# A change to a kernel

A Trainium2 kernel in raw Bass. Each change is traced through the code before it is run; then its result is given, and at the end why.

## The reference

~~~python
import numpy as np
import jax
import jax.numpy as jnp
def _softmax(x, axis=-1):
    return jax.nn.softmax(x, axis=axis)
def _gelu(x):
    return jax.nn.gelu(x, approximate=True)
def _silu(x):
    return jax.nn.silu(x)
def _sigmoid(x):
    return jax.nn.sigmoid(x)
def _layernorm(x, axis=-1, eps=1e-05):
    m = jnp.mean(x, axis=axis, keepdims=True)
    v = jnp.var(x, axis=axis, keepdims=True)
    return (x - m) / jnp.sqrt(v + eps)
def _scatter_add(tgt, idx, src, axis=0):
    return tgt.at[idx].add(src)
def _segment_sum(src, seg, n):
    return jax.ops.segment_sum(src, seg, n)
kernel_name = 'mk_rec_standalone_d1_rec_r8_cd14e1'
def setup_inputs(seed: int=0):
    np.random.seed(seed)
    _w = jnp.asarray
    def _rec_inputs():
        import jax
        import jax.numpy as jnp
        _rk = jax.random.key(seed)
        r_F = -7.10856e-05 + 0.999911 * jax.random.normal(jax.random.fold_in(_rk, 1), (2048, 64, 128), jnp.float32)
        return r_F
    r_F = _rec_inputs()
    def _L0_rec_setup():
        import jax, jax.numpy as jnp
        import numpy as np
        B, NF, D = (1024, 64, 128)
        key = jax.random.key(seed)
        k1, k2, k3, k4 = jax.random.split(key, 4)
        F = jax.random.normal(k1, (B, NF, D), dtype=jnp.float32)
        W = jax.random.normal(k2, (NF, NF, D), dtype=jnp.float32) * 0.05
        K_w = jax.random.normal(k3, (D, D), dtype=jnp.float32) * (1.0 / np.sqrt(D))
        Q_w = jax.random.normal(k4, (D, D), dtype=jnp.float32) * (1.0 / np.sqrt(D))
        return {'F': F, 'W': W, 'K_w': K_w, 'Q_w': Q_w}
    _L0_rec_all = _L0_rec_setup()
    _L0_rec_in = {k: v for k, v in _L0_rec_all.items() if k in ('W', 'K_w', 'Q_w')}
    del _L0_rec_all
    return {'r_F': r_F, 'L0_rec_W': _L0_rec_in['W'], 'L0_rec_K_w': _L0_rec_in['K_w'], 'L0_rec_Q_w': _L0_rec_in['Q_w']}
def reference(r_F, L0_rec_W, L0_rec_K_w, L0_rec_Q_w):
    import jax
    import jax.numpy as jnp
    def _L0_rec_ref(F, W, K_w, Q_w):
        import jax, jax.numpy as jnp
        import numpy as np
        B, NF, D = (1024, 64, 128)
        Kf = jnp.einsum('bjd,ed->bje', F, K_w)
        S = jnp.einsum('bid,bjd->bij', F, Kf)
        out = jnp.einsum('bij,ijd->bid', S, W)
        out = out + jnp.einsum('bid,ed->bie', F, Q_w)
        return out
    y = _L0_rec_ref(r_F, L0_rec_W, L0_rec_K_w, L0_rec_Q_w)
    return y
_drawn_inputs = setup_inputs
def setup_inputs(seed=0):
    import zlib
    import numpy as np
    out = dict(_drawn_inputs(seed))
    spreads = {}
    factors = {}
    for name, (base, spread) in spreads.items():
        noise = np.random.default_rng([zlib.crc32(name.encode()), seed]).standard_normal(out[name].shape)
        drawn = base * np.exp(spread * noise) if base else spread * noise
        out[name] = jnp.asarray(drawn.astype(out[name].dtype))
    for name, factor in factors.items():
        out[name] = (out[name] * factor).astype(out[name].dtype)
    return out
~~~

## The kernel

This version passes the check below.

~~~python
from contextlib import ExitStack
import concourse.bass as bass
from concourse import mybir
F32 = mybir.dt.float32
F32R = mybir.dt.float32r
ALU = mybir.AluOpType
COPY = mybir.ActivationFunctionType.Copy
P = 128
D = 128
N = 64
B = 2048
TILES = B // P
UNITS = 8
UB = P // UNITS
TOK = UB * N
KP = UB // 2
HALF = N // 2
IR = HALF // UNITS
BANK = 512
CK = BANK // (2 * N)
CHUNKS = UNITS * TOK // BANK
FIRST = 4
FC = D + BANK
CUT = D + BANK // 2
PIECES = FIRST * TOK // BANK
PAIRS = UNITS // 2
RING = 6
SPLIT = 3
OBUF = 5
WARM = 7
LATE = 2
FILL = {1: 0, 2: 56}
FILL.update((t, 108) for t in range(3, TILES - 1))
FILL[TILES - 1] = 132
BOTH = [v for v in range(FIRST, TILES * UNITS) if v in (4, 5) or v >= UNITS and v % UNITS in (0, 4, 6)]
def build(nc, first, f_0, f_t, w, out):
    with ExitStack() as ctx:
        def sbuf(name, shape, dt=F32):
            return ctx.enter_context(nc.sbuf_tensor(name, shape, dt))
        def psum(name, shape):
            return ctx.enter_context(nc.psum_tensor(name, shape, F32))
        def sem(name):
            return ctx.enter_context(nc.semaphore(name))
        f_ring = sbuf("f_ring", [D, RING, 2, KP, 2, N])
        f_hi = sbuf("f_hi", [D, SPLIT, TOK], F32R)
        f_lo = sbuf("f_lo", [D, SPLIT, TOK], F32R)
        kf = sbuf("kf", [D, UNITS, KP, 2, N])
        s_t = sbuf("s_t", [P, HALF, P])
        w_sb = sbuf("w_sb", [P, HALF, D])
        q_out = sbuf("q_out", [D, 2, N, P])
        o_sb = sbuf("o_sb", [D, OBUF, IR, 2, P])
        raw = o_sb[:, 0:2, :, :, :].rearrange("d o x s b -> d (o x s b)")
        k_raw, q_raw = raw[:, 0:D], raw[:, FC:FC + D]
        f_raw = [raw[:, D:FC], raw[:, FC + D:2 * FC]]
        k_hi = sbuf("k_hi", [D, D], F32R)
        k_lo = sbuf("k_lo", [D, D], F32R)
        q_hi = sbuf("q_hi", [D, D], F32R)
        q_lo = sbuf("q_lo", [D, D], F32R)
        zeros = f_hi[:, 2, 0:P]
        ps = psum("ps", [P, 8, BANK])
        first_in = [sem(f"first_in{n}") for n in range(4)]
        f_first = [sem(f"f_first{n}") for n in range(PIECES)]
        f_in = [sem(f"f_in{n}") for n in range(RING)]
        w_in = sem("w_in")
        o_stored = [sem(f"o_stored{n}") for n in range(OBUF)]
        zeros_done = sem("zeros_done")
        khi_done, klo_done = sem("khi_done"), sem("klo_done")
        qhi_done, qlo_done = sem("qhi_done"), sem("qlo_done")
        fhi_first, fhi_dve, flo_first = sem("fhi_first"), sem("fhi_dve"), sem("flo_first")
        fhi_done, flo_done = sem("fhi_done"), sem("flo_done")
        k_done, kf_copied = sem("k_done"), sem("kf_copied")
        q_done, q_copied = sem("q_done"), sem("q_copied")
        s_done, s_copied, s_copied_act = sem("s_done"), sem("s_copied"), sem("s_copied_act")
        o_done, out_done = sem("o_done"), sem("out_done")
        o_half, out_half = sem("o_half"), sem("out_half")
        def row_bank(t, k):
            return [0, 6, 4, 0, 2, 6, 4, 0][k] if t == TILES - 1 else 2 * k % 8
        def stored(slot, n):
            last = (TILES - 1) * UNITS
            return sum(16 if b >= last else 32 for b in range(slot, n, OBUF))
        def q_bank(c):
            late = c - (TILES * CHUNKS - LATE)
            return ps[:, 4 + late if late >= 0 else (2 * c + 1) % 8, :]
        def wait(eng, semaphore, count):
            if count > 0:
                eng.wait_ge(semaphore, count)
        def f_cols(c):
            return f_ring[:, c // 4, c // 2 % 2, c % 2 * CK:(c % 2 + 1) * CK, :, :].rearrange("d k h i -> d (k h i)")
        def half_cols(h):
            return slice(h * (BANK // 2), (h + 1) * (BANK // 2))
        def piece_cols(c):
            return slice(c % 2 * BANK, (c % 2 + 1) * BANK)
        def f_unit(v):
            return f_ring[:, v // 2 % RING, v % 2, :, :, :].rearrange("d k h i -> d (k h i)")
        def f_loads(v):
            return v // 2 // RING + (1 if v // 2 % RING >= 2 else 0)
        def scores_of(p):
            return ps[:, 2 * p:2 * p + 2, :].rearrange("p e (k s m) -> p s m (e k)", k=KP, s=2)
        def same_cols(p):
            return slice(2 * p * KP, 2 * (p + 1) * KP)
        def cross_cols(p):
            return slice(N + 2 * p * KP, N + 2 * (p + 1) * KP)
        def scores_of_unit(e):
            return ps[:, e, :].rearrange("p (k s m) -> p s m k", k=KP, s=2)
        def same_unit(e):
            return slice(e * KP, (e + 1) * KP)
        def cross_unit(e):
            return slice(N + e * KP, N + (e + 1) * KP)
        lower, upper = slice(0, N), slice(N, P)
        block = ctx.enter_context(nc.Block())
        @block.sync
        def _(sp):
            def load_first(c):
                sp.dma_start(f_cols(c), f_0[c, :, :]).then_inc(f_first[c], 16)
            def load_f(p):
                sp.dma_start(f_ring[:, p % RING, :, :, :, :].rearrange("d u k h i -> d (u k h i)"),
                             f_t[p, :, :]).then_inc(f_in[p % RING], 16)
            def store(t, k):
                n = t * UNITS + k
                sp.wait_ge(out_done, n + 1)
                src = o_sb[:, n % OBUF, :, :, :].rearrange("d x s b -> d (x s b)")
                if t == TILES - 1:
                    sp.dma_start(out[t, k, :, :], src).then_inc(o_stored[n % OBUF], 16)
                    return
                for part in (slice(0, D // 2), slice(D // 2, D)):
                    sp.dma_start(out[t, k, part, :], src[part, :]).then_inc(o_stored[n % OBUF], 16)
            sp.dma_start(raw[:, 0:CUT], first[:, 0:CUT]).then_inc(first_in[0], 16)
            sp.dma_start(raw[:, FC + CUT:2 * FC], first[:, FC + CUT:2 * FC]).then_inc(first_in[3], 16)
            for c in range(2, PIECES):
                load_first(c)
            load_first(0)
            load_first(1)
            for p in range(2, RING):
                load_f(p)
            sp.dma_start(w_sb[:, :, :].rearrange("j m d -> j (m d)"), w).then_inc(w_in, 16)
            for t in range(TILES):
                if t >= 1:
                    for k in range(4, UNITS):
                        store(t - 1, k)
                if t < TILES - 1:
                    for k in range(4):
                        store(t, k)
            t = TILES - 1
            slot = t * UNITS % OBUF
            half = o_sb[:, slot, :, :, :].rearrange("d (h x) s b -> d h (x s b)", h=2)
            sp.wait_ge(out_half, 1)
            sp.dma_start(out[t, 0, :, 0:IR * P], half[:, 0, :]).then_inc(o_stored[slot], 16)
            sp.wait_ge(out_done, t * UNITS + 1)
            sp.dma_start(out[t, 0, :, IR * P:2 * IR * P], half[:, 1, :]).then_inc(o_stored[slot], 16)
            for k in range(1, UNITS):
                store(t, k)
            for n in range(OBUF):
                sp.wait_ge(o_stored[n], stored(n, TILES * UNITS) + (16 if n == slot else 0))
        @block.scalar
        def _(act):
            def split_first(c):
                act.wait_ge(f_first[c], 16)
                wait(act, q_done, 2 * (c // 2 - SPLIT) + 2)
                nc.scalar.activation(f_hi[:, c // 2 % SPLIT, piece_cols(c)], f_cols(c), COPY).then_inc(fhi_first, 1)
            def split_f(v):
                if v >= TILES * UNITS:
                    return
                act.wait_ge(f_in[v // 2 % RING], 16 * f_loads(v))
                act.wait_ge(q_done, 2 * (v - SPLIT) + 2)
                nc.scalar.activation(f_hi[:, v % SPLIT, :], f_unit(v), COPY).then_inc(fhi_done, 1)
            def copy_kf(t, c):
                act.wait_ge(k_done, t * CHUNKS + c + 1)
                nc.scalar.activation(kf[:, c // 2, c % 2 * CK:(c % 2 + 1) * CK, :, :].rearrange("d k h i -> d (k h i)"),
                                     ps[:, 2 * c % 8, :], COPY).then_inc(kf_copied, 1)
            def copy_q(t, c):
                act.wait_ge(q_done, t * CHUNKS + c + 1)
                if c == 0:
                    wait(act, out_done, (t - 1) * UNITS)
                at = c * CK
                nc.scalar.activation(
                    q_out[:, t % 2, :, :].rearrange("d i (h b) -> d i h b", h=2)[:, :, :, at:at + CK],
                    q_bank(t * CHUNKS + c).rearrange("d (k h i) -> d i h k", k=CK, h=2),
                    COPY).then_inc(q_copied, 1)
            def copy_s(t, p):
                act.wait_ge(s_done, t * UNITS + 2 * p + 2)
                src, same, cross = scores_of(p), same_cols(p), cross_cols(p)
                nc.scalar.activation(s_t[:, :, same], src[:, 0, :, :], COPY)
                nc.scalar.activation(s_t[upper, :, cross], src[lower, 1, :, :], COPY)
                nc.scalar.activation(s_t[lower, :, cross], src[upper, 1, :, :], COPY).then_inc(s_copied_act, 1)
            def load_next(t, j):
                p = t * PAIRS + j + RING
                if p < TILES * PAIRS:
                    act.wait_ge(s_done, t * UNITS + 2 * j + 2)
                    act.dma_start(f_ring[:, p % RING, :, :, :, :].rearrange("d u k h i -> d (u k h i)"),
                                  f_t[p, :, :]).then_inc(f_in[p % RING], 16)
            act.dma_start(raw[:, CUT:FC], first[:, CUT:FC]).then_inc(first_in[1], 16)
            act.dma_start(raw[:, FC:FC + CUT], first[:, FC:FC + CUT]).then_inc(first_in[2], 16)
            act.wait_ge(first_in[0], 16)
            nc.scalar.activation(k_hi[:, :], k_raw, COPY).then_inc(khi_done, 1)
            act.wait_ge(first_in[1], 16)
            nc.scalar.activation(f_hi[:, 0, half_cols(1)], f_raw[0][:, half_cols(1)], COPY).then_inc(fhi_first, 1)
            act.wait_ge(first_in[2], 16)
            nc.scalar.activation(q_hi[:, :], q_raw, COPY).then_inc(qhi_done, 1)
            act.wait_ge(first_in[3], 16)
            nc.scalar.activation(f_hi[:, 0, piece_cols(1)], f_raw[1], COPY).then_inc(fhi_first, 1)
            copy_kf(0, 0)
            copy_q(0, 0)
            split_first(3)
            copy_kf(0, 1)
            copy_q(0, 1)
            copy_kf(0, 2)
            split_first(5)
            copy_q(0, 2)
            copy_kf(0, 3)
            copy_q(0, 3)
            split_first(7)
            for c in range(4, CHUNKS):
                copy_kf(0, c)
                copy_q(0, c)
                if c == 7:
                    split_f(6)
                if c == 9:
                    split_f(7)
                if c == 13:
                    split_f(9)
            split_f(10)
            for t in range(1, TILES):
                copy_s(t - 1, 1)
                copy_s(t - 1, 3)
                load_next(t - 1, 0)
                for c in range(CHUNKS):
                    copy_kf(t, c)
                    if t < TILES - 1 or c < CHUNKS - LATE:
                        copy_q(t, c)
                    if c in (3, 7, 11):
                        load_next(t - 1, c // 4 + 1)
                    if c % 4 == 1:
                        split_f(t * UNITS + 3 + c // 2)
                split_f((t + 1) * UNITS + 2)
            t, e = TILES - 1, UNITS - 1
            copy_s(t, 1)
            copy_s(t, 2)
            act.wait_ge(s_done, t * UNITS + e + 1)
            src, same, cross = scores_of_unit(e), same_unit(e), cross_unit(e)
            nc.scalar.activation(s_t[:, :, same], src[:, 0, :, :], COPY)
            nc.scalar.activation(s_t[upper, :, cross], src[lower, 1, :, :], COPY)
            nc.scalar.activation(s_t[lower, :, cross], src[upper, 1, :, :], COPY).then_inc(s_copied_act, 1)
            for c in range(CHUNKS - LATE, CHUNKS):
                copy_q(t, c)
        @block.vector
        def _(dve):
            def low_half(h):
                nc.vector.tensor_tensor(f_lo[:, 0, half_cols(h)], f_raw[0][:, half_cols(h)], f_hi[:, 0, half_cols(h)].bitcast(F32),
                                        ALU.subtract).then_inc(flo_first, 1)
            def low_piece(c):
                slot, cols = c // 2 % SPLIT, piece_cols(c)
                nc.vector.tensor_tensor(f_lo[:, slot, cols], f_raw[1] if c == 1 else f_cols(c), f_hi[:, slot, cols].bitcast(F32),
                                        ALU.subtract).then_inc(flo_first, 1)
            def low_first(c):
                dve.wait_ge(fhi_first, (c + 3) // 2)
                low_piece(c)
            def both_first(c):
                dve.wait_ge(f_first[c], 16)
                wait(dve, q_done, 2 * (c // 2 - SPLIT) + 2)
                if c == 4:
                    dve.wait_ge(k_done, 1)
                nc.vector.tensor_copy(f_hi[:, c // 2 % SPLIT, piece_cols(c)], f_cols(c)).then_inc(fhi_dve, 1)
                dve.wait_ge(fhi_dve, c // 2 + 1)
                low_piece(c)
            def low_unit(v):
                nc.vector.tensor_tensor(f_lo[:, v % SPLIT, :], f_unit(v), f_hi[:, v % SPLIT, :].bitcast(F32),
                                        ALU.subtract).then_inc(flo_done, 1)
            def low_f(v):
                if v >= TILES * UNITS:
                    return
                dve.wait_ge(fhi_done, sum(1 for x in range(FIRST, v + 1) if x not in BOTH))
                low_unit(v)
            def both_f(v):
                if v >= TILES * UNITS:
                    return
                dve.wait_ge(f_in[v // 2 % RING], 16 * f_loads(v))
                dve.wait_ge(q_done, 2 * (v - SPLIT) + 2)
                nc.vector.tensor_copy(f_hi[:, v % SPLIT, :], f_unit(v)).then_inc(fhi_dve, 1)
                dve.wait_ge(fhi_dve, 4 + sum(1 for x in BOTH if x <= v))
                low_unit(v)
            def copy_s(t, p):
                dve.wait_ge(s_done, t * UNITS + 2 * p + 2)
                src, same, cross = scores_of(p), same_cols(p), cross_cols(p)
                nc.vector.tensor_copy(s_t[:, :, same], src[:, 0, :, :])
                nc.vector.tensor_copy(s_t[upper, :, cross], src[lower, 1, :, :])
                nc.vector.tensor_copy(s_t[lower, :, cross], src[upper, 1, :, :]).then_inc(s_copied, 1)
            def sum_out(t, k):
                n = t * UNITS + k
                dve.wait_ge(o_done, n + 1)
                if k == 0:
                    dve.wait_ge(q_copied, (t + 1) * CHUNKS)
                again = 16 if n - OBUF == (TILES - 1) * UNITS else 0
                wait(dve, o_stored[n % OBUF], stored(n % OBUF, n) + again)
                bank = row_bank(t, k)
                nc.vector.tensor_tensor(
                    o_sb[:, n % OBUF, :, :, :].rearrange("d x s b -> d s x b"),
                    ps[:, bank:bank + 2, :].rearrange("d s (x b) -> d s x b", x=IR),
                    q_out[:, t % 2, :, :].rearrange("d (s m) b -> d s m b", s=2)[:, :, k * IR:(k + 1) * IR, :],
                    ALU.add).then_inc(out_done, 1)
            def half_sum(half):
                t = TILES - 1
                m = half * (IR // 2)
                return nc.vector.tensor_tensor(
                    o_sb[:, t * UNITS % OBUF, m:m + IR // 2, :, :].rearrange("d x s b -> d s x b"),
                    ps[:, 2 * half:2 * half + 2, 0:BANK // 2].rearrange("d s (x b) -> d s x b", x=IR // 2),
                    q_out[:, t % 2, :, :].rearrange("d (s m) b -> d s m b", s=2)[:, :, m:m + IR // 2, :],
                    ALU.add)
            nc.vector.memset(zeros.bitcast(F32), 0.0).then_inc(zeros_done, 1)
            dve.wait_ge(first_in[0], 16)
            nc.vector.tensor_copy(f_hi[:, 0, half_cols(0)], f_raw[0][:, half_cols(0)]).then_inc(fhi_dve, 1)
            dve.wait_ge(fhi_dve, 1)
            low_half(0)
            dve.wait_ge(khi_done, 1)
            nc.vector.tensor_tensor(k_lo[:, :], k_raw, k_hi[:, :].bitcast(F32),
                                    ALU.subtract).then_inc(klo_done, 1)
            dve.wait_ge(fhi_first, 1)
            low_half(1)
            dve.wait_ge(qhi_done, 1)
            nc.vector.tensor_tensor(q_lo[:, :], q_raw, q_hi[:, :].bitcast(F32),
                                    ALU.subtract).then_inc(qlo_done, 1)
            low_first(1)
            for c in range(2, PIECES, 2):
                both_first(c)
                low_first(c + 1)
            both_f(4)
            both_f(5)
            low_f(6)
            low_f(7)
            both_f(8)
            low_f(9)
            for t in range(TILES - 1):
                v = (t + 1) * UNITS
                copy_s(t, 0)
                low_f(v + 2)
                copy_s(t, 2)
                low_f(v + 3)
                both_f(v + 4)
                low_f(v + 5)
                both_f(v + 6)
                low_f(v + 7)
                both_f(v + 8)
                low_f(v + 9)
                for k in range(UNITS):
                    sum_out(t, k)
            t = TILES - 1
            copy_s(t, 0)
            e = UNITS - 2
            dve.wait_ge(s_done, t * UNITS + e + 1)
            src, same, cross = scores_of_unit(e), same_unit(e), cross_unit(e)
            nc.vector.tensor_copy(s_t[:, :, same], src[:, 0, :, :])
            nc.vector.tensor_copy(s_t[upper, :, cross], src[lower, 1, :, :])
            nc.vector.tensor_copy(s_t[lower, :, cross], src[upper, 1, :, :]).then_inc(s_copied, 1)
            n = t * UNITS
            dve.wait_ge(o_half, 1)
            dve.wait_ge(q_copied, TILES * CHUNKS)
            dve.wait_ge(o_stored[n % OBUF], stored(n % OBUF, n))
            half_sum(0).then_inc(out_half, 1)
            dve.wait_ge(o_done, n + 1)
            half_sum(1).then_inc(out_done, 1)
            for k in range(1, UNITS):
                sum_out(t, k)
        @block.tensor
        def _(pe):
            def three(dst, w_hi, w_lo, hi, lo):
                nc.tensor.matmul(dst, w_hi[:, :], hi, start=True, stop=False)
                nc.tensor.matmul(dst, w_hi[:, :], lo, start=False, stop=False)
                return nc.tensor.matmul(dst, w_lo[:, :], hi, start=False, stop=True)
            def k_product(c):
                three(ps[:, 2 * c % 8, :], k_hi, k_lo, f_hi[:, c // 2 % SPLIT, piece_cols(c)],
                      f_lo[:, c // 2 % SPLIT, piece_cols(c)]).then_inc(k_done, 1)
            def q_product(c):
                three(q_bank(c), q_hi, q_lo, f_hi[:, c // 2 % SPLIT, piece_cols(c)],
                      f_lo[:, c // 2 % SPLIT, piece_cols(c)]).then_inc(q_done, 1)
            def k_halves():
                pe.wait_ge(khi_done, 1)
                for h in range(2):
                    dst, cols = ps[:, 0, half_cols(h)], half_cols(h)
                    pe.wait_ge(fhi_first if h else fhi_dve, 1)
                    nc.tensor.matmul(dst, k_hi[:, :], f_hi[:, 0, cols], start=True, stop=False)
                    pe.wait_ge(flo_first, h + 1)
                    nc.tensor.matmul(dst, k_hi[:, :], f_lo[:, 0, cols], start=False, stop=False)
                    pe.wait_ge(klo_done, 1)
                    ins = nc.tensor.matmul(dst, k_lo[:, :], f_hi[:, 0, cols], start=False, stop=True)
                ins.then_inc(k_done, 1)
            def project(t):
                for c in range(CHUNKS):
                    n = t * CHUNKS + c
                    if n == 0:
                        k_halves()
                        pe.wait_ge(qlo_done, 1)
                        q_product(n)
                        continue
                    if n < PIECES:
                        pe.wait_ge(flo_first, n + 2)
                    elif n % 2 == 0:
                        pe.wait_ge(flo_done, n // 2 - FIRST + 1)
                    if c >= 4:
                        pe.wait_ge(kf_copied, n - 3)
                    elif t >= 1:
                        pe.wait_ge(s_copied_act if c % 2 else s_copied, (t - 1) * 2 + c // 2 + 1)
                    k_product(n)
                    if c >= 4:
                        pe.wait_ge(q_copied, n - 3)
                    if t < TILES - 1 or c < CHUNKS - LATE:
                        q_product(n)
                    if t >= 1:
                        for x in range(FILL[t] * c // CHUNKS, FILL[t] * (c + 1) // CHUNKS):
                            pe.wait_ge(zeros_done, 1)
            def scores(t, e):
                v = t * UNITS + e
                for k in range(KP):
                    for h in range(2):
                        rows = f_ring[:, v // 2 % RING, v % 2, k, h, :].rearrange("d (s m) -> d s m", s=2)
                        if h:
                            rows = rows[:, ::-1, :]
                        ins = nc.tensor.matmul(ps[h * N:(h + 1) * N, e, k * N:(k + 1) * N],
                                               kf[:, e, k, h, :], rows, start=True, stop=True)
                ins.then_inc(s_done, 1)
            def scores_tile(t):
                for e in range(UNITS):
                    if t == 0:
                        pe.wait_ge(kf_copied, max(2 * e + 2, 13 + e // 2))
                        if e % 2:
                            pe.wait_ge(q_copied, 13 + e // 2)
                        if e == 0:
                            for c in range(2):
                                pe.wait_ge(f_first[c], 16)
                    elif e % 2 == 0:
                        pe.wait_ge(out_done, (t - 1) * UNITS + 5 + e // 2)
                    scores(t, e)
            def row_block(t, k):
                bank = row_bank(t, k)
                split = t == TILES - 1 and k == 0
                for x in range(IR):
                    m = k * IR + x
                    at, col = (bank + 2 * (x // 2), x % 2 * P) if split else (bank, x * P)
                    for s in range(2):
                        half = slice(s * N, (s + 1) * N)
                        cols = s_t[half, m, :].rearrange("p (h b) -> p h b", h=2)
                        if s:
                            cols = cols[:, ::-1, :]
                        ins = nc.tensor.matmul(ps[:, at + s, col:col + P], w_sb[half, m, :], cols,
                                               start=True, stop=True)
                    if split and x == IR // 2 - 1:
                        ins.then_inc(o_half, 1)
                ins.then_inc(o_done, 1)
            def rows_tile(t):
                if t == 0:
                    pe.wait_ge(w_in, 16)
                if t == TILES - 1:
                    pe.wait_ge(s_copied_act, 2 * t + 2)
                    for c in range(CHUNKS - LATE, CHUNKS):
                        q_product(t * CHUNKS + c)
                    pe.wait_ge(s_copied, 2 * t + 2)
                    pe.wait_ge(s_copied_act, 2 * t + 3)
                for k in range(UNITS):
                    if t == TILES - 1 and k >= 3:
                        pe.wait_ge(out_half if k == 3 else out_done, 1 if k == 3 else t * UNITS + k - 3)
                    elif k >= 4:
                        pe.wait_ge(out_done, t * UNITS + k - 3)
                    elif t < TILES - 1:
                        pe.wait_ge(kf_copied, (t + 1) * CHUNKS + 13 + k)
                        pe.wait_ge(q_copied, min((t + 1) * CHUNKS + 13 + k, TILES * CHUNKS - LATE))
                    elif k == 2:
                        pe.wait_ge(q_copied, TILES * CHUNKS)
                    row_block(t, k)
            pe.wait_ge(zeros_done, 1)
            for n in range(WARM):
                nc.tensor.matmul(ps[:, 0, :], zeros, zeros.unsqueeze(1).broadcast_to([D, BANK // P, P]), start=True, stop=True)
            project(0)
            for t in range(TILES):
                scores_tile(t)
                if t < TILES - 1:
                    project(t + 1)
                rows_tile(t)
def kernel(r_F, L0_rec_W, L0_rec_K_w, L0_rec_Q_w):
    import numpy as np
    import concourse.bacc as bacc
    from concourse.bass_utils import run_bass_kernel_spmd
    f = np.asarray(r_F).reshape(B // (2 * UB), 2 * TOK, D)
    k_t, q_t = np.asarray(L0_rec_K_w).T, np.asarray(L0_rec_Q_w).T
    arrays = {
        "first": np.concatenate([k_t, f[0, 0:BANK].T, q_t, f[0, BANK:2 * BANK].T], 1),
        "f_0": np.ascontiguousarray(f[:2].reshape(PIECES, BANK, D).transpose(0, 2, 1)),
        "f_t": np.ascontiguousarray(f.transpose(0, 2, 1)),
        "w": np.ascontiguousarray(np.asarray(L0_rec_W).reshape(2, HALF, N, D).transpose(0, 2, 1, 3)).reshape(P, HALF * D),
    }
    nc = bacc.Bacc("TRN2", target_bir_lowering=False, num_devices=1, dynamic_dma_scratch_size=1024)
    args = [nc.dram_tensor(n, a.shape, F32, kind="ExternalInput").ap() for n, a in arrays.items()]
    out = nc.dram_tensor("out", (TILES, UNITS, D, 2 * IR * P), F32, kind="ExternalOutput").ap()
    build(nc, *args, out)
    r = run_bass_kernel_spmd(nc, [arrays], core_ids=[0])
    o = np.asarray(r.results[0]["out"]).reshape(TILES, UNITS, D, IR, 2, 2, N)
    return np.ascontiguousarray(o.transpose(0, 6, 5, 4, 1, 3, 2)).reshape(B, N, D)
~~~

## The check

Each version is built for the chip and then run in the instruction-level simulator with its race detector on. The run must end, and the outputs must be finite and agree with the reference within bounds. A version can fail by a data race, a semaphore race, a deadlock, NaN or inf, wrong values, a read of memory that it has not written, or a refusal by the build. The simulator fills memory that was never written with NaN and refuses most reads of bytes that still belong to an earlier tile.

## Change 1, to the kernel above

~~~diff
--- before.py
+++ after.py
@@ -29,6 +29,7 @@
 OBUF = 5
 WARM = 7
 LATE = 2
+HALVES = 1
 FILL = {1: 0, 2: 56}
 FILL.update((t, 108) for t in range(3, TILES - 1))
 FILL[TILES - 1] = 132
@@ -73,11 +74,9 @@
         s_done, s_copied, s_copied_act = sem("s_done"), sem("s_copied"), sem("s_copied_act")
         o_done, out_done = sem("o_done"), sem("out_done")
         o_half, out_half = sem("o_half"), sem("out_half")
+        q_copied_dve = sem("q_copied_dve")
         def row_bank(t, k):
             return [0, 6, 4, 0, 2, 6, 4, 0][k] if t == TILES - 1 else 2 * k % 8
-        def stored(slot, n):
-            last = (TILES - 1) * UNITS
-            return sum(16 if b >= last else 32 for b in range(slot, n, OBUF))
         def q_bank(c):
             late = c - (TILES * CHUNKS - LATE)
             return ps[:, 4 + late if late >= 0 else (2 * c + 1) % 8, :]
@@ -118,12 +117,8 @@
             def store(t, k):
                 n = t * UNITS + k
                 sp.wait_ge(out_done, n + 1)
-                src = o_sb[:, n % OBUF, :, :, :].rearrange("d x s b -> d (x s b)")
-                if t == TILES - 1:
-                    sp.dma_start(out[t, k, :, :], src).then_inc(o_stored[n % OBUF], 16)
-                    return
-                for part in (slice(0, D // 2), slice(D // 2, D)):
-                    sp.dma_start(out[t, k, part, :], src[part, :]).then_inc(o_stored[n % OBUF], 16)
+                sp.dma_start(out[t, k, :, :],
+                             o_sb[:, n % OBUF, :, :, :].rearrange("d x s b -> d (x s b)")).then_inc(o_stored[n % OBUF], 16)
             sp.dma_start(raw[:, 0:CUT], first[:, 0:CUT]).then_inc(first_in[0], 16)
             sp.dma_start(raw[:, FC + CUT:2 * FC], first[:, FC + CUT:2 * FC]).then_inc(first_in[3], 16)
             for c in range(2, PIECES):
@@ -141,16 +136,19 @@
                     for k in range(4):
                         store(t, k)
             t = TILES - 1
-            slot = t * UNITS % OBUF
-            half = o_sb[:, slot, :, :, :].rearrange("d (h x) s b -> d h (x s b)", h=2)
-            sp.wait_ge(out_half, 1)
-            sp.dma_start(out[t, 0, :, 0:IR * P], half[:, 0, :]).then_inc(o_stored[slot], 16)
-            sp.wait_ge(out_done, t * UNITS + 1)
-            sp.dma_start(out[t, 0, :, IR * P:2 * IR * P], half[:, 1, :]).then_inc(o_stored[slot], 16)
-            for k in range(1, UNITS):
+            for k in range(HALVES):
+                slot = (t * UNITS + k) % OBUF
+                half = o_sb[:, slot, :, :, :].rearrange("d (h x) s b -> d h (x s b)", h=2)
+                sp.wait_ge(out_half, k + 1)
+                sp.dma_start(out[t, k, :, 0:IR * P], half[:, 0, :]).then_inc(o_stored[slot], 16)
+                sp.wait_ge(out_done, t * UNITS + k + 1)
+                sp.dma_start(out[t, k, :, IR * P:2 * IR * P], half[:, 1, :]).then_inc(o_stored[slot], 16)
+            for k in range(HALVES, UNITS):
                 store(t, k)
             for n in range(OBUF):
-                sp.wait_ge(o_stored[n], stored(n, TILES * UNITS) + (16 if n == slot else 0))
+                in_halves = [k for k in range(HALVES) if (t * UNITS + k) % OBUF == n]
+                uses = len(range(n, TILES * UNITS, OBUF)) + len(in_halves)
+                sp.wait_ge(o_stored[n], 16 * uses)
         @block.scalar
         def _(act):
             def split_first(c):
@@ -240,8 +238,15 @@
             nc.scalar.activation(s_t[:, :, same], src[:, 0, :, :], COPY)
             nc.scalar.activation(s_t[upper, :, cross], src[lower, 1, :, :], COPY)
             nc.scalar.activation(s_t[lower, :, cross], src[upper, 1, :, :], COPY).then_inc(s_copied_act, 1)
-            for c in range(CHUNKS - LATE, CHUNKS):
-                copy_q(t, c)
+            copy_q(t, CHUNKS - 2)
+            act.wait_ge(q_copied_dve, 1)
+            at = P // 2 - CK
+            for s in range(2):
+                rows = slice(s * HALF + IR, (s + 1) * HALF)
+                ins = nc.scalar.activation(
+                    q_out[:, t % 2, :, :].rearrange("d i (h b) -> d i h b", h=2)[:, rows, :, at:at + CK],
+                    q_bank(TILES * CHUNKS - 1).rearrange("d (k h i) -> d i h k", k=CK, h=2)[:, rows, :, :], COPY)
+            ins.then_inc(q_copied, 1)
         @block.vector
         def _(dve):
             def low_half(h):
@@ -289,21 +294,22 @@
                 dve.wait_ge(o_done, n + 1)
                 if k == 0:
                     dve.wait_ge(q_copied, (t + 1) * CHUNKS)
-                again = 16 if n - OBUF == (TILES - 1) * UNITS else 0
-                wait(dve, o_stored[n % OBUF], stored(n % OBUF, n) + again)
+                again = 1 if 0 <= n - OBUF - (TILES - 1) * UNITS < HALVES else 0
+                wait(dve, o_stored[n % OBUF], (n // OBUF + again) * 16)
                 bank = row_bank(t, k)
                 nc.vector.tensor_tensor(
                     o_sb[:, n % OBUF, :, :, :].rearrange("d x s b -> d s x b"),
                     ps[:, bank:bank + 2, :].rearrange("d s (x b) -> d s x b", x=IR),
                     q_out[:, t % 2, :, :].rearrange("d (s m) b -> d s m b", s=2)[:, :, k * IR:(k + 1) * IR, :],
                     ALU.add).then_inc(out_done, 1)
-            def half_sum(half):
+            def half_sum(k, half):
                 t = TILES - 1
                 m = half * (IR // 2)
+                bank, col = (2 * half, 0) if k == 0 else (row_bank(t, k), half * (BANK // 2))
                 return nc.vector.tensor_tensor(
-                    o_sb[:, t * UNITS % OBUF, m:m + IR // 2, :, :].rearrange("d x s b -> d s x b"),
-                    ps[:, 2 * half:2 * half + 2, 0:BANK // 2].rearrange("d s (x b) -> d s x b", x=IR // 2),
-                    q_out[:, t % 2, :, :].rearrange("d (s m) b -> d s m b", s=2)[:, :, m:m + IR // 2, :],
+                    o_sb[:, (t * UNITS + k) % OBUF, m:m + IR // 2, :, :].rearrange("d x s b -> d s x b"),
+                    ps[:, bank:bank + 2, col:col + BANK // 2].rearrange("d s (x b) -> d s x b", x=IR // 2),
+                    q_out[:, t % 2, :, :].rearrange("d (s m) b -> d s m b", s=2)[:, :, k * IR + m:k * IR + m + IR // 2, :],
                     ALU.add)
             nc.vector.memset(zeros.bitcast(F32), 0.0).then_inc(zeros_done, 1)
             dve.wait_ge(first_in[0], 16)
@@ -350,14 +356,33 @@
             nc.vector.tensor_copy(s_t[:, :, same], src[:, 0, :, :])
             nc.vector.tensor_copy(s_t[upper, :, cross], src[lower, 1, :, :])
             nc.vector.tensor_copy(s_t[lower, :, cross], src[upper, 1, :, :]).then_inc(s_copied, 1)
-            n = t * UNITS
-            dve.wait_ge(o_half, 1)
-            dve.wait_ge(q_copied, TILES * CHUNKS)
-            dve.wait_ge(o_stored[n % OBUF], stored(n % OBUF, n))
-            half_sum(0).then_inc(out_half, 1)
-            dve.wait_ge(o_done, n + 1)
-            half_sum(1).then_inc(out_done, 1)
-            for k in range(1, UNITS):
+            dve.wait_ge(q_done, TILES * CHUNKS)
+            at = P // 2 - CK
+            for s in range(2):
+                rows = slice(s * HALF, s * HALF + IR)
+                ins = nc.vector.tensor_copy(
+                    q_out[:, t % 2, :, :].rearrange("d i (h b) -> d i h b", h=2)[:, rows, :, at:at + CK],
+                    q_bank(TILES * CHUNKS - 1).rearrange("d (k h i) -> d i h k", k=CK, h=2)[:, rows, :, :])
+            ins.then_inc(q_copied_dve, 1)
+            for k in range(HALVES):
+                n = t * UNITS + k
+                if k == 0:
+                    dve.wait_ge(o_half, 1)
+                    dve.wait_ge(q_copied, TILES * CHUNKS - 1)
+                    dve.wait_ge(q_copied_dve, 1)
+                else:
+                    dve.wait_ge(o_done, n + 1)
+                if k == 1:
+                    dve.wait_ge(q_copied, TILES * CHUNKS)
+                again = 1 if 0 <= k - OBUF < HALVES else 0
+                dve.wait_ge(o_stored[n % OBUF], (n // OBUF + again) * 16)
+                half_sum(k, 0).then_inc(out_half, 1)
+                if k == 0:
+                    dve.wait_ge(o_done, n + 1)
+                half_sum(k, 1).then_inc(out_done, 1)
+            if HALVES == 1:
+                dve.wait_ge(q_copied, TILES * CHUNKS)
+            for k in range(HALVES, UNITS):
                 sum_out(t, k)
         @block.tensor
         def _(pe):
@@ -463,6 +488,7 @@
                         pe.wait_ge(q_copied, min((t + 1) * CHUNKS + 13 + k, TILES * CHUNKS - LATE))
                     elif k == 2:
                         pe.wait_ge(q_copied, TILES * CHUNKS)
+                        pe.wait_ge(q_copied_dve, 1)
                     row_block(t, k)
             pe.wait_ge(zeros_done, 1)
             for n in range(WARM):
~~~

### Trace

Step 1, the diff in order.
- `HALVES = 1`, a new constant.
- New semaphore `q_copied_dve`; `stored` is deleted.
- `store` issues one DMA per block (16 on `o_stored`) where tiles 0..14 used two (32).
- The SP tail becomes a loop over `HALVES`; the final `o_stored` counts are recomputed.
- ACT tail: `copy_q(t, 14)` stays whole; chunk 15 is copied for rows 4..31 and 36..63 only, after `q_copied_dve`.
- `sum_out`: new `o_stored` count. `half_sum` takes `k` and selects bank and column.
- DVE tail: waits `q_done`, copies rows 0..3 and 32..35 of chunk 15, then runs the half sums with split waits.
- PE: one more wait before `row_block(15, 2)`.

Step 2, names. `stored` had three uses: `sum_out`, the half-sum wait and the SP final wait. All three are rewritten, so no dangling name remains. `slot` is now local to the SP loop. `half_sum(k, half)` is called only as `half_sum(k, 0)` and `half_sum(k, 1)`. One semaphore joins roughly fifty; the Trainium skill's overview gives 256 per core. SBUF is unchanged.

Step 3, `o_stored` arithmetic. Does `(n // OBUF + again) * 16` equal the increments of all earlier users of the slot?
- n=3: 0, and `wait` skips it.
- n=5: 1*16; block 0 has stored once. Correct.
- n=67: slot 2, 13*16; users 2, 7, .., 62 are 13 blocks. Correct.
- n=120: slot 0, `half` wait 24*16; users 0, 5, .., 115 are 24. `again` there tests `0 <= k - OBUF`, -5, so 0. Correct.
- n=125: `n - OBUF - 120` = 0, so `again` = 1 and the wait is 26*16; 24 whole stores plus two halves give 26. Correct.
- n=126: 126-5-120 = 1, not below 1; slot 1, 25*16; users 1..121 are 25. Correct.

SP end: slot 0 has `len(range(0,128,5))` = 26 plus 1, so 27*16 = 24+2+1 stores. Slot 3 has 25, and 3, 8, .., 123 are 25. The totals match.

Could different DMAs meet one wait? The skill's DMA page says an intermediate value of a shared semaphore says nothing when two DMAs are in flight. Block n's store follows `out_done >= n+1`, and that sum waited for every earlier store of its slot, so one DMA per slot is in flight. The exception is the two halves of block 120, and no wait sits between their counts: only 26*16 and 27*16 follow. No mixed count is waited on.

Step 4, the store shape. `out[t, k, :, :]` is [128, 1024]; the source `d x s b` is 4*2*128 = 1024. The halves cover columns 0..511 and 512..1023, as before.

Step 5, when bank 5 gets chunk 255. `q_bank(254)` is bank 4 and `q_bank(255)` bank 5. PE waits `s_copied_act >= 32`: two ACT copies for each of tiles 0..14 make 30, plus `copy_s(15,1)` and `copy_s(15,2)`. The latter read banks 4 and 5, so both are free. PE issues both products, each raising `q_done`, to 255 and 256. In `project(15)` `q_product` stops at c=13, so 256 is reached only by chunk 255.

Step 6, bank conflicts. DVE reads bank 5 after `dve.wait_ge(q_done, TILES * CHUNKS)`. Meanwhile ACT may read bank 7 (unit 7) or bank 4 (chunk 254), and PE may write banks 0..3 (k=0) or 6,7 (k=1). PE reaches those only after `s_copied >= 32` and `s_copied_act >= 33`, so the unit 6 and 7 scores are read out. ACT touches bank 5 only after `act.wait_ge(q_copied_dve, 1)`, so DVE and ACT are kept apart there. That wait also carries ACT past `q_done` 256, which ACT does not name itself. PE writes banks 4 and 5 for k=2 after `q_copied >= 256` and `q_copied_dve >= 1`, so both readers are closed. Later, DVE reads banks 0..3 while ACT is on bank 5. All different banks.

Step 7, shapes and columns of the partial copies. `at = P // 2 - CK` = 60, equal to 15*4. The destination view is [128, 64, 2, 64] cut to [128, 4, 2, 4] on DVE and [128, 28, 2, 4] on ACT. The source `(k h i) -> i h k` is [128, 64, 2, 4] cut by the same rows. DVE rows are 0..3 and 32..35; ACT rows are 4..31 and 36..63. Together that is 64 rows with no overlap. One fp32 PSUM input on each is legal for both engines.

Step 8, does each sum see finished `q_out`? Block k uses i = s*32 + 4k .. +3. For k=0 these are exactly DVE's rows. Before `half_sum(0,0)`, DVE waits `q_copied >= 255` and `q_copied_dve >= 1`. `q_copied` rises only on ACT, in order; 255 means chunks 0..254 are in, and `q_copied_dve` covers chunk 255, including the same-engine read after write, which the skill's Vector page says needs a semaphore. Only the second of the two DVE copies increments; queue order on DVE is strict FIFO and the first precedes it, with the waited-on final copy behind it. The ACT pair follows the same form, with `ins.then_inc(q_copied, 1)` on the later one. For k>=1, `if HALVES == 1: dve.wait_ge(q_copied, TILES * CHUNKS)` stands before the loop, so 256 is met.

Concurrent with the half sums, ACT writes rows 4..31 and 36..63, disjoint from the rows being read. Concurrent with DVE's copy, ACT may write columns 56..59 and 120..123 for chunk 254; DVE writes 60..63 and 124..127. Disjoint bytes.

Step 9, DVE's new write into `q_out[:, 1]` against old users. The last readers were `sum_out(13, k)`, on DVE itself. Order to this point also runs through PE: `scores_tile` waits on `out_done` beyond tile 13's sums before the products behind `q_done` 256. ACT's older writes of tile 13 were awaited by `sum_out(13,0)` through `q_copied`. Ordered.

Step 10, `half_sum`. For k=0, `bank, col = (2 * half, 0)`: banks 0,1 then 2,3, columns 0..255, the placement `row_block` uses in its split. Output rows m = 0..1 and 2..3 of slot 0; q rows `k * IR + m` equal m. The alternative branch never runs with `HALVES` 1.

Step 11, can the tail lock? DVE now stops at `q_done` 256 before any half sum. PE reaches that product needing `s_copied_act` 32, which ACT gives before its unit 7 copy; that copy needs `s_done` 128, already issued by PE. DVE's unit 6 copy (`s_copied` 32) precedes its stop, so PE's later waits are met. ACT waits `q_copied_dve`, which DVE raises without needing ACT's remaining work. DVE then needs `o_half`; PE gives it in k=0 with no wait on the new copies. PE k=2 needs ACT's 256, then proceeds. k=3 waits `out_half` 1, k=4 `out_done` 121; block 125 waits for SP's halves, which SP issues on `out_half` and `out_done`. No cycle.

Step 12, weighing. Every hunk closes. The riskiest new access is DVE's read of bank 5 beside ACT's read of it and PE's k=2 overwrite; `act.wait_ge(q_copied_dve, 1)` and `pe.wait_ge(q_copied_dve, 1)` close it. The forecast is that the version passes.

Verdict before the run: it passes the check (chance of passing: 95 in 100).

### Result

The version passed the check.

## Why change 1 passed

A near version failed with a data race:

~~~text
PsumBankConflict: PSUM bank conflict (core 0): Activation READ(ps) and the earlier DVE READ(ps) both use PSUM bank 5, partitions 0-31, and nothing orders them: the earlier instruction is DVE instruction #405 and engine Activation is only synchronized with DVE instructions through #397.
Prior Instruction I-2791 : DVE TensorCopy out=[dt.float32@q_out_set+12348:[[16384, 128], [64, 8], [1, 4]]] in=[dt.float32@ps_set+2592:[[4096, 128], [1, 4], [64, 2], [128, 4]]]  update:S[q_copied_dve]++1
[cut]
~~~

From that version to this one:

~~~diff
--- before.py
+++ after.py
@@ -240,5 +240,5 @@
             nc.scalar.activation(s_t[lower, :, cross], src[upper, 1, :, :], COPY).then_inc(s_copied_act, 1)
             copy_q(t, CHUNKS - 2)
-            act.wait_ge(q_done, TILES * CHUNKS)
+            act.wait_ge(q_copied_dve, 1)
             at = P // 2 - CK
             for s in range(2):
~~~

The tightest place is PSUM bank 5 at the tail. `q_bank(TILES * CHUNKS - 1)` resolves to bank 5, and its evacuation is now divided: DVE reads rows 0..3 and 32..35, ACT reads rows 4..31 and 36..63. The elements are disjoint, but all lie in one bank across all partitions.

The PSUM page says two engines on one bank × quadrant collide, two reads included, even at disjoint columns; the message applies the same rule to two reads.

The line that keeps it right is `act.wait_ge(q_copied_dve, 1)`. The increment sits on the second of DVE's two copies, so ACT starts on bank 5 after DVE has finished there.

The near version had `act.wait_ge(q_done, TILES * CHUNKS)` in that place. That orders ACT behind the PE product only, and DVE waits on the same count, so both readers are released together. The message names the pair: an Activation READ of bank 5 against I-2791, a DVE TensorCopy whose input offset 2592 is 5*512 + 32, the copy of rows 32..35 that updates `q_copied_dve`. ACT was synchronized only through DVE #397, short of #405.

PE's later overwrite for k = 2 is held by `pe.wait_ge(q_copied, TILES * CHUNKS)` and `pe.wait_ge(q_copied_dve, 1)`.

The trace in hindsight. Step 6 decided it: it tied ACT's access to bank 5 to `act.wait_ge(q_copied_dve, 1)`, the very line whose absence fails the near version.

The recount agrees: `o_stored` waits of 24*16 (n=120), 26*16 (n=125) and 25*16 (n=126), columns 60..63, and `s_copied_act` 32 and 33.

The pass settles, for the simulator, the store counts, the split row ranges and the absence of a cycle in the tail. Step 8's reliance on DVE queue order, with the increment on the second copy only, raised no race report; a run on the chip is not run. No step leaned on left-out lines.

To carry over. When one PSUM bank's evacuation is divided between ScalarE and VectorE within the same quadrants, check that one engine waits on the other's completion and not merely on the matmul's, since even two reads of disjoint columns in one bank × quadrant conflict.
